# A change to a kernel

A Trainium2 kernel in raw Bass. Each change is traced through the code before it is run; then its result is given, and at the end why.

## The inputs

From the reference program:

~~~python
kernel_name = 'mk_seq_postln_d1_jaxref_r4_92fd38'
_drawn_inputs = setup_inputs
def setup_inputs(seed: int=0):
    np.random.seed(seed)
    _w = jnp.asarray
    def _L0_attn_setup():
        import jax, jax.numpy as jnp
        import numpy as np
        EMBED_DIM = 256
        PROJ_DIM = 64
        key = jax.random.key(seed)
        kx, kq, kk = jax.random.split(key, 3)
        x = jax.random.normal(kx, (8, 1024, EMBED_DIM), dtype=jnp.float32)
        scale = 1.0 / PROJ_DIM ** 0.5
        q_proj = jax.random.normal(kq, (EMBED_DIM, PROJ_DIM), dtype=jnp.float32) * scale
        k_proj = jax.random.normal(kk, (EMBED_DIM, PROJ_DIM), dtype=jnp.float32) * scale
        return {'x': x, 'q_proj': q_proj, 'k_proj': k_proj}
    _L0_attn_in = _L0_attn_setup()
    def _L0_ffn_setup():
        import jax, jax.numpy as jnp
        import numpy as np
        B, S, D, H, E, F, K = (2, 256, 256, 16, 8, 1024, 2)
        EPS = 1e-05
        def _layernorm(x, g, b):
            mu = jnp.mean(x, axis=-1, keepdims=True)
            var = jnp.mean(jnp.square(x - mu), axis=-1, keepdims=True)
            return (x - mu) * jax.lax.rsqrt(var + EPS) * g + b
        key = jax.random.key(seed)
        ks = jax.random.split(key, 12)
        w = lambda k, shape: jax.random.normal(k, shape, dtype=jnp.float32) * 0.02
        return {'x': jax.random.normal(ks[0], (B, S, D), dtype=jnp.float32), 'ln1_g': jnp.ones((D,), jnp.float32), 'ln1_b': jnp.zeros((D,), jnp.float32), 'ln2_g': jnp.ones((D,), jnp.float32), 'ln2_b': jnp.zeros((D,), jnp.float32), 'Wq': w(ks[1], (D, D)), 'Wk': w(ks[2], (D, D)), 'Wv': w(ks[3], (D, D)), 'Wo': w(ks[4], (D, D)), 'Wg': w(ks[5], (D, E)), 'W1': w(ks[6], (E, D, F)), 'b1': jnp.zeros((E, F), jnp.float32), 'W2': w(ks[7], (E, F, D)), 'b2': jnp.zeros((E, D), jnp.float32)}
    _L0_ffn_in = _L0_ffn_setup()
    _d = {'L0_attn_x': _L0_attn_in['x'], 'L0_attn_q_proj': _L0_attn_in['q_proj'], 'L0_attn_k_proj': _L0_attn_in['k_proj'], 'L0_ffn_ln1_g': _L0_ffn_in['ln1_g'], 'L0_ffn_ln1_b': _L0_ffn_in['ln1_b'], 'L0_ffn_ln2_g': _L0_ffn_in['ln2_g'], 'L0_ffn_ln2_b': _L0_ffn_in['ln2_b'], 'L0_ffn_Wq': _L0_ffn_in['Wq'], 'L0_ffn_Wk': _L0_ffn_in['Wk'], 'L0_ffn_Wv': _L0_ffn_in['Wv'], 'L0_ffn_Wo': _L0_ffn_in['Wo'], 'L0_ffn_Wg': _L0_ffn_in['Wg'], 'L0_ffn_W1': _L0_ffn_in['W1'], 'L0_ffn_b1': _L0_ffn_in['b1'], 'L0_ffn_W2': _L0_ffn_in['W2'], 'L0_ffn_b2': _L0_ffn_in['b2']}
    _x0 = _d['L0_attn_x']
    _d['L0_attn_x'] = jax.random.normal(jax.random.fold_in(jax.random.key(seed), 1), (1, 4096, 256), dtype=_x0.dtype)
    del _x0
    return _d
def setup_inputs(seed=0):
    import zlib
    import numpy as np
    out = dict(_drawn_inputs(seed))
    spreads = {'L0_ffn_ln1_g': (1.0, 0.6),
     'L0_ffn_ln1_b': (0.0, 0.8),
     'L0_ffn_ln2_g': (1.0, 0.6),
     'L0_ffn_ln2_b': (0.0, 0.409),
     'L0_ffn_b1': (0.0, 0.618),
     'L0_ffn_b2': (0.0, 0.1)}
    factors = {'L0_ffn_Wq': 8.0, 'L0_ffn_Wk': 8.0}
    for name, (base, spread) in spreads.items():
        noise = np.random.default_rng([zlib.crc32(name.encode()), seed]).standard_normal(out[name].shape)
        drawn = base * np.exp(spread * noise) if base else spread * noise
        out[name] = jnp.asarray(drawn.astype(out[name].dtype))
    for name, factor in factors.items():
        out[name] = (out[name] * factor).astype(out[name].dtype)
    return out
~~~

## The kernel

This version passes the check below. Parts that the changes do not touch are left out, as marked.

~~~python
import concourse.bass as bass
from concourse import mybir
from concourse.alu_op_type import AluOpType as ALU
from contextlib import ExitStack
F32 = mybir.dt.float32
F32R = mybir.dt.float32r
BF16 = mybir.dt.bfloat16
F16 = mybir.dt.float16
U32 = mybir.dt.uint32
I32 = mybir.dt.int32
ACT = mybir.ActivationFunctionType
AX = mybir.AxisListType
ds = bass.ds
P = 128
TOKENS, D = 4096, 256
HALVES = D // P
TILES = TOKENS // P
CHUNK = 512
CHUNKS = TOKENS // CHUNK
TPC = CHUNK // P
PROJ = 64
HEADS, DH = 16, 16
# ... lines 23 to 35 left out
O_COLS = DH + 1
HALF = CHUNK // 2
SIDE = TOKENS // 2
UNITS = SIDE // P
KCH = SIDE // CHUNK
PAIR = 2 * CHUNKS
RING = HEADS * CHUNKS
Q_BUFS = 4
LEAD = 2
SQ = 32
# ... lines 46 to 49 left out
VISITS = ((0, 0, CHUNK),) + tuple((p, lo, lo + HALF) for p in range(1, UNITS // 2) for lo in (0, HALF))
SLOTS = tuple(range(10, 25))
COPY_SLOT, TURN_SLOT = 8, 10
RELU_PAIRS = (1, 3)
FINISH_SLOTS = (0, 2)
RING_BLOCKS = 2 * UNITS + 1
TURN_BLOCK = 2 * TURN_SLOT + 2
# ... lines 57 to 61 left out
    return max(n for n, (pair, lo, hi) in enumerate(VISITS) if pair == t // 2)
class Chain:
    def __init__(self, eng, sem):
        self.eng, self.sem, self.base, self.n = eng, sem, 0, 0
    def enter(self, it, per):
        self.outer, self.per, self.before = self.base, per, self.n
        self.base, self.n = self.base + self.n + it * per, 0
    def leave(self, rounds):
        assert self.n == self.per, (self.n, self.per)
        self.base, self.n = self.outer, self.before + self.per * rounds
# ... lines 72 to 76 left out
def linear_attention(nc, dram, keep):
    with ExitStack() as ctx:
        def sb(name, shape, dt=F32):
            return ctx.enter_context(nc.sbuf_tensor(name, shape, dt))
        def ps(name, shape, dt=F32):
            return ctx.enter_context(nc.psum_tensor(name, shape, dt))
        def sem(name):
            return ctx.enter_context(nc.semaphore(name))
        x_all, v_all, ident = keep["x_all"], keep["v_all"], keep["ident"]
# ... lines 86 to 134 left out
        block = ctx.enter_context(nc.Block())
        def per_chunk(eng, body):
            with eng.Fori(0, CHUNKS // 2 - 1) as it:
                for b in range(2):
                    body(eng.snap(it * 2 + b), b, True)
# ... lines 140 to 142 left out
        def _(sp):
            sp.dma_start(proj_q[:, :, :], dram["q_proj"].rearrange("(j p) e -> p j e", p=P)).then_inc(proj_in, 16)
            sp.dma_start(proj_k[:, :, :], dram["k_proj"].rearrange("(j p) e -> p j e", p=P)).then_inc(proj_in, 16)
            with sp.Fori(0, CHUNKS // 2) as it:
                for b in range(2):
                    c = it * 2 + b
                    sp.wait_ge(x_in_free, c + 1)
                    sp.dma_start(x_in[:, b, :, :], x_chunks[ds(c, 1), :, :, :].rearrange("a p t d -> (a p) t d")
# ... lines 151 to 156 left out
            sp.sem_inc(parts_free, 2)
            with sp.Fori(0, CHUNKS // 2) as it:
                for b in range(2):
                    c = it * 2 + b
                    for s in range(2):
                        sp.wait_ge(low_ready, c * 5 + (s + 6))
                        dst = dram["qs"][:, P * s:P * s + P, ds(c * CHUNK, CHUNK)]
                        sp.dma_start(dst.rearrange("n p t -> p n t"), parts[:, b, s, :, :].bitcast(F32)
                                     ).then_inc(parts_out[b], 16)
                    for s in range(2):
                        sp.wait_ge(low_ready, c * 5 + (s + 8))
                        for n in range(PARTS):
                            dst = dram["ks"][n, P * s:P * s + P, :, ds(c * HALF, HALF)]
# ... lines 170 to 172 left out
                    for j in range(HALVES):
                        dst = dram["kd"][:, P * j:P * j + P, ds(c * HALF, HALF)]
# ... lines 175 to 177 left out
                    sp.sem_inc(parts_free, 1)
# ... lines 179 to 182 left out
        def _(pool):
            nc.gpsimd.memset(ident[:, :], 0.0).then_inc(consts_set, 1)
            nc.gpsimd.memset(kv[:, :], 0.0).then_inc(consts_set, 1)
            pool.wait_ge(consts_set, 2)
            nc.gpsimd.affine_select(out=ident[:, :], in_=ident[:, :], compare_op=ALU.not_equal, fill=1.0,
# ... lines 188 to 192 left out
        def _(pe):
            pe.sem_inc(x_in_free, 2)
            pe.wait_ge(consts_set, 4)
            pe.wait_ge(proj_in, 32)
            def turn_x(c, b):
                pe.wait_ge(x_in_full[b], (c + (2 - b)) * 8)
                for j in range(HALVES):
                    for t in range(TPC):
                        last = nc.tensor.transpose(tr_ps[:, j, P * t:P * t + P], x_in[:, b, t, P * j:P * j + P],
                                                   ident[:, :])
                last.then_inc(xT_in_psum, 1)
            def features(c, b, more):
# ... lines 205 to 213 left out
                if more:
# ... lines 215 to 221 left out
                pe.sem_inc(x_in_free, 1)
            turn_x(0, 0)
            per_chunk(pe, features)
            with pe.Fori(0, CHUNKS // 2) as it:
# ... lines 226 to 235 left out
            def turn(c, b):
                pe.wait_ge(hn_ready, c + 1)
                for j in range(HALVES):
                    for t in range(TPC):
                        last = nc.tensor.transpose(tr_ps[:, j, P * t:P * t + P], hn[:, b, t, P * j:P * j + P], ident[:, :])
                last.then_inc(hnT_in_psum, 1)
            def project(c, b, more):
# ... lines 243 to 250 left out
                for t in range(TPC):
# ... lines 252 to 256 left out
                    if t == 1 and more:
                        turn(c + 1, 1 - b)
            turn(0, 0)
            per_chunk(pe, project)
        @block.scalar
        def _(act):
            act.preload_act_table(ACT.Exp)
            with act.Fori(0, CHUNKS // 2) as it:
                for b in range(2):
# ... lines 266 to 271 left out
                    nc.scalar.activation(q_feat[:, ds(c * CHUNK, CHUNK)], qf_ps, ACT.Exp).then_inc(feat_ready, 1)
            act.wait_ge(feat_ready, 2 * CHUNKS)
            act.sem_inc(num_in_psum, 2)
            with act.Fori(0, CHUNKS // 2) as it:
                for b in range(2):
                    c = it * 2 + b
                    act.wait_ge(num_in_psum, c + 1)
                    nc.scalar.activation(q_here[:, b, :], q_feat[:, ds(c * CHUNK, CHUNK)], ACT.Copy
# ... lines 280 to 286 left out
            act.sem_inc(v_copied, 2)
# ... lines 288 to 292 left out
            def split(c, b, more):
                act.wait_ge(parts_free, c + 1)
                for s in range(4):
                    act.wait_ge(qk_in_psum, c * 4 + (s + 1))
                    nc.scalar.activation(parts[:, b, s, 0, :], qk_ps[:, s, :], ACT.Copy,
                                         scale=(DH ** -0.5 if s < 2 else 1.0)).then_inc(high_ready, 1)
                act.wait_ge(diff_ready, c + 1)
                nc.scalar.activation(parts[:, b, 4, 0, :], k_diff[:, :, :], ACT.Copy).then_inc(high_ready, 1)
                if more:
                    gain_and_bias(c + 1, 1 - b)
                for n in range(2):
                    act.wait_ge(v_in_psum, c * 2 + (n + 1))
                    nc.scalar.activation(v_all[:, ds(c * TPC + 2 * n, 2), :], v_ps[:, 2 * n:2 * n + 2, :],
# ... lines 306 to 309 left out
        def _(dve):
            ch = Chain(dve, dve_chain)
            dve.wait_ge(consts_set, 4)
            with dve.Fori(0, CHUNKS) as c:
                dve.wait_ge(kv_in_psum, c + 1)
                nc.vector.tensor_tensor(kv[:, 0:D], kv[:, 0:D], kv_ps, ALU.add).then_inc(kv_added, 1)
                dve.wait_ge(kv_added, c + 1)
            dve.wait_ge(x_all_full, 16)
            dve.sem_inc(y_ready, 2 * TPC)
            def tile(c, t):
                return x_all[:, ds(c * TPC + t, 1), :].rearrange("p a d -> p (a d)")
            def keep_rows(c):
# ... lines 322 to 325 left out
                ch.inc(nc.vector.tensor_scalar(stats[:, ds(c * TPC * 6, TPC * 6)], stats_here[:, :], 1.0, None, ALU.mult))
                ch.inc(nc.vector.tensor_scalar(x_all[:, ds(c * TPC, TPC), :], y_here[:, :, :], 1.0, None, ALU.mult))
                ch.wait()
            def reciprocal_std(n):
# ... lines 330 to 332 left out
                nc.vector.tensor_scalar(std[:, :], mean_var[:, :, 1], EPS, None, ALU.add).then_inc(var_ready, 1)
# ... lines 334 to 336 left out
            with dve.Fori(0, CHUNKS // 2) as it:
                ch.enter(it, 2 * (2 + 2 * TPC + 2))
                for b in range(2):
                    c = it * 2 + b
                    dve.wait_ge(num_in_psum, c + 3)
                    ch.inc(nc.vector.tensor_scalar(z[:, :], num_ps[:, b, :, D], Z_EPS, None, ALU.add))
# ... lines 343 to 345 left out
                    for t in range(TPC):
                        ch.inc(nc.vector.scalar_tensor_tensor(y_here[:, t, :], num_ps[:, b, t, 0:D], z[:, t:t + 1],
                                                              tile(c, t), ALU.mult, ALU.add))
                    keep_rows(c)
                    dve.sem_inc(y_ready, TPC)
                ch.leave(CHUNKS // 2)
            reciprocal_std(0)
            with dve.Fori(0, CHUNKS) as c:
                ch.enter(c, 2 * TPC + 2)
                for t in range(TPC):
                    ch.inc(nc.vector.tensor_scalar(
                        y_here[:, t, :], tile(c, t), mean_var[:, ds(c * TPC + t, 1), 0], rstd[:, ds(c * TPC + t, 1)],
                        ALU.subtract, ALU.mult))
# ... lines 359 to 361 left out
            dve.sem_inc(x1_ready, 1)
            dve.sem_inc(low_ready, 5)
            def normalize(c, b):
                for t in range(TPC):
                    last = nc.vector.tensor_scalar(
                        hn[:, b, t, :], tile(c, t), mean_var[:, ds(c * TPC + t, 1), 0], rstd[:, ds(c * TPC + t, 1)],
                        ALU.subtract, ALU.mult)
                last.then_inc(hn_ready, 1)
            def split(c, b, more):
                for s in range(4):
                    if s == 2:
                        dve.wait_ge(high_ready, c * 5 + 4)
                        nc.vector.tensor_scalar(k_diff[:, :, :], qk_ps[:, 2:4, HALF:CHUNK], 1.0, None, ALU.mult
# ... lines 375 to 379 left out
                    nc.vector.scalar_tensor_tensor(parts[:, b, s, 1, :], qk_ps[:, s, :], DH ** -0.5 if s < 2 else 1.0,
                                                   parts[:, b, s, 0, :].bitcast(F32), ALU.mult, ALU.subtract
# ... lines 382 to 386 left out
                if more:
                    normalize(c + 1, 1 - b)
            normalize(0, 0)
            per_chunk(dve, split)
def softmax_attention(nc, dram, keep):
    with ExitStack() as ctx:
        def sb(name, shape, dt=F32):
            return ctx.enter_context(nc.sbuf_tensor(name, shape, dt))
        def ps(name, shape, dt=F32):
            return ctx.enter_context(nc.psum_tensor(name, shape, dt))
        def sem(name):
            return ctx.enter_context(nc.semaphore(name))
        v_all, ident = keep["v_all"], keep["ident"]
        q_stage = sb("q_stage", [TOP_ROW + AROWS, Q_BUFS * CHUNK], F32R)
# ... lines 401 to 407 stand in the diff
        excess = sb("excess", [P, CHUNK])
        unit_max = sb("unit_max", [P, 2, TPC, 2 * KCH])
        tile_max = sb("tile_max", [P, TPC])
# ... lines 411 to 422 stand in the diff
        m_done, m_read, excess_ready = sem("m_done"), sem("m_read"), sem("excess_ready")
# ... lines 424 to 432 stand in the diff
            def load_head(h, par):
                for side, at in ((0, 0), (1, TOP_ROW)):
                    for n, part in enumerate(K_PARTS):
                        sp.dma_start(k_ring[at + DH * n:at + DH * n + DH, ds(par, 1), :].bitcast(F32).rearrange("r a k -> r (a k)"),
                                     dram["ks"][part, ds(h * DH, DH), side, :]).then_inc(head_in, 16)
                for n, part in enumerate(K_PARTS):
                    sp.dma_start(kd_ring[DH * n:DH * n + DH, ds(par, 1), :].bitcast(F32).rearrange("r a k -> r (a k)"),
                                 dram["kd"][part, ds(h * DH, DH), :]).then_inc(head_in, 16)
            def load_q(h, qc, buf):
                for at in (0, TOP_ROW):
                    for n, part in enumerate(Q_PARTS):
                        sp.dma_start(q_stage[at + DH * n:at + DH * n + DH, ds(buf * CHUNK, CHUNK)].bitcast(F32),
                                     dram["qs"][part, ds(h * DH, DH), ds(qc * CHUNK, CHUNK)]).then_inc(q_in, 16)
            def rows(n, buf):
                sp.wait_ge(max_ready, n + 1)
                for at in (0, TOP_ROW):
                    for r in range(MROWS):
                        row = q_stage[at + SROWS + r:at + SROWS + r + 1, ds(buf * CHUNK, CHUNK)].bitcast(F32)
# ... lines 451 to 469 stand in the diff
                    n = qc + LEAD + 1
                    load_q(sp.snap(h + n // CHUNKS), n % CHUNKS, n % Q_BUFS)
                if ahead:
# ... lines 473 to 507 stand in the diff
                pool.sem_inc(v_ready, 1)
            def split_max(n):
                pool.wait_ge(max_ready, n)
                pool.wait_ge(tile_max_done, n + 1)
                nc.gpsimd.tensor_tensor(neg_max[:, :], no_max[:, :], tile_max[:, :], ALU.subtract).then_inc(max_split, 1)
                nc.gpsimd.tensor_tensor(max_parts[:, 0, 0:TPC], no_max[:, :], tile_max[:, :], ALU.subtract).then_inc(max_split, 1)
# ... lines 514 to 522 stand in the diff
            pool.wait_ge(tile_max_done, 1)
            nc.gpsimd.tensor_tensor(neg_max[:, :], no_max[:, :], tile_max[:, :], ALU.subtract).then_inc(max_split, 1)
            nc.gpsimd.tensor_tensor(max_parts[:, 0, 0:TPC], no_max[:, :], tile_max[:, :], ALU.subtract).then_inc(max_split, 1)
# ... lines 526 to 532 stand in the diff
                    h = pair * 2 + par
# ... lines 534 to 546 stand in the diff
                    pe.wait_ge(head_in, (it * 2 + (c // CHUNKS + 1)) * HEAD_DMAS)
            def max_pair(it, c, t):
                par, buf = c % PAIR // CHUNKS, c % Q_BUFS
                col = buf * CHUNK + P * (t // KCH)
                key = CHUNK * (t % KCH)
                for k, at in enumerate((0, TOP_ROW)):
                    b = block_of(t, k)
                    past = [r for r in RELU_PAIRS if block_of(r, 0) in (b - 3, b - 3 + RING_BLOCKS)]
                    if past and c * RING_BLOCKS + b > 2:
                        done = sum(r < t for r in RELU_PAIRS)
                        pe.wait_ge(excess_ready, it * (PAIR * len(RELU_PAIRS)) + (c * len(RELU_PAIRS) + done))
                    elif c * RING_BLOCKS + b > 2:
                        pe.wait_ge(m_read, it * (PAIR * RING_BLOCKS) + (c * RING_BLOCKS + b - 2))
                    ring = kd_ring if k == 0 and t in RELU_PAIRS else k_ring
                    nc.tensor.matmul(m_ps[:, b % 3, :], q_stage[at:at + SROWS, col:col + P],
                                     ring[at:at + SROWS, par, key:key + CHUNK], start=True, stop=True).then_inc(m_done, 1)
            def scores(it, c, t):
                par, buf = c % PAIR // CHUNKS, c % Q_BUFS
                if c * UNITS + t > 1:
                    pe.wait_ge(exp_done, it * (PAIR * UNITS) + (c * UNITS + t - 1))
                for k, at in enumerate((0, TOP_ROW)):
                    last = nc.tensor.matmul(s_ps[:, t % 2, k, :], k_ring[at:at + AROWS, par, P * t:P * t + P],
                                            q_stage[at:at + AROWS, buf * CHUNK:buf * CHUNK + CHUNK], start=True, stop=True)
                last.then_inc(s_done, 1)
            def values(it, c, visit):
                par, i = c % PAIR // CHUNKS, it * PAIR + c
                if visit == 0 and c > 0:
                    pe.wait_ge(o_copied, i)
                if visit == 0 and c % CHUNKS == 0:
                    pe.wait_ge(v_ready, it * 2 + (c // CHUNKS + 1))
                pair, lo, hi = VISITS[visit]
                for t in (2 * pair, 2 * pair + 1):
                    for k in range(2):
                        at = SQ * (2 * (t % 2) + k)
                        last = nc.tensor.matmul(o_ps[at:at + SQ, lo:hi], v_here[:, par, first_tile(t) + 2 * k, :],
# ... lines 582 to 594 stand in the diff
                pe.wait_ge(rows_in, (it * PAIR + (c + 1)) * ROW_DMAS)
                for t in range(UNITS):
                    scores(it, c, t)
                    if ahead:
                        max_pair(it, c + LEAD, t)
                    for visit, slot in enumerate(SLOTS):
                        if slot == t:
# ... lines 602 to 609 stand in the diff
                    max_pair(0, n, t)
            chunk(0, 0, True)
            for it in range(HEADS // 2 - 1):
                for c in range(1, PAIR + 1):
                    chunk(it, c, True)
            for c in range(1, PAIR):
                chunk(HEADS // 2 - 1, c, c + LEAD < PAIR)
            pe.wait_ge(exp_done, RING * UNITS)
# ... lines 618 to 624 stand in the diff
            def excess_pair(n, t):
                act.wait_ge(m_done, n * (2 * UNITS) + (2 * t + 1))
# ... lines 627 to 632 stand in the diff
                    if ahead and t in RELU_PAIRS:
                        excess_pair(i + LEAD, t)
                    act.wait_ge(s_done, i * UNITS + (t + 1))
                    if not first:
                        act.wait_ge(pv_done, i * len(VISITS) + (visit_of(t) + 1 - len(VISITS)))
                    nc.scalar.activation(probs[:, t, :, :], s_ps[:, t % 2, :, :], ACT.Exp).then_inc(exp_done, 1)
                    if t == COPY_SLOT and not first:
                        copy_o(i)
            for n in range(LEAD):
                for t in RELU_PAIRS:
                    excess_pair(n, t)
            chunk(0, True, first=True)
            with act.Fori(1, RING - LEAD) as i:
                chunk(i, True)
            for i in range(RING - LEAD, RING):
                chunk(i, False)
            copy_o(RING)
        @block.vector
        def _(dve):
            nc.vector.memset(unit_max[:, :, :, :], LEAST).then_inc(unit_set, 1)
            nc.vector.memset(no_max[:, :], 0.0).then_inc(unit_set, 1)
            nc.vector.memset(max_parts[:, :, :].bitcast(F32), 0.0).then_inc(unit_set, 1)
            dve.wait_ge(unit_set, 3)
            def pair(n, t, b, skip):
                qt, j = t // KCH, t % KCH
                if t in RELU_PAIRS:
                    dve.wait_ge(excess_ready, n * len(RELU_PAIRS) + (RELU_PAIRS.index(t) + 1))
                    dve.wait_ge(m_done, n * (2 * UNITS) + (2 * t + 2))
                    dve.sem_inc(dve_passed, 1)
                    nc.vector.tensor_tensor_reduce(excess[:, :], m_ps[:, block_of(t, 1) % 3, :], excess[:, :], 1.0, LEAST,
                                                   ALU.add, ALU.max, unit_max[:, b, qt, 2 * j:2 * j + 1]
                                                   ).then_inc(m_read, 2 + skip)
                    return
                for k in range(2):
# ... lines 667 to 678 stand in the diff
                    nc.vector.tensor_reduce(tile_max[:, :], unit_max[:, b, :, :], AX.X, ALU.max).then_inc(tile_max_done, 1)
                if step == 1:
# ... lines 681 to 714 stand in the diff
    ch.wait()
    nc.vector.tensor_scalar(std[:, :], mean_var[:, :, 1], EPS, None, ALU.add).then_inc(var_ready, 1)
    dve.wait_ge(std_ready, n + 1)
    ch.inc(nc.vector.reciprocal(rstd[:, :], std[:, :]))
    ch.wait()
def output_projection(nc, dram, keep):
    with ExitStack() as ctx:
        def sb(name, shape, dt=F32):
            return ctx.enter_context(nc.sbuf_tensor(name, shape, dt))
        def sem(name):
            return ctx.enter_context(nc.semaphore(name))
        x1, x2, ident = keep["x_all"], keep["v_all"], keep["ident"]
# ... lines 727 to 732 left out
        of_head = sb("of_head", [P, CHUNKS, HEADS, DH])
        banks = ctx.enter_context(nc.psum_tensor("banks_o", [P, 8, CHUNK], F32))
# ... lines 735 to 741 left out
        block = ctx.enter_context(nc.Block())
        @block.sync
        def _(sp):
            sp.dma_start(z_in[:, :], dram["z"]).then_inc(z_full, 16)
            sp.dma_start(w_o[:, :, :], dram["Wo"].rearrange("(j p) e -> p j e", p=P)).then_inc(wo_in, 16)
            for c in range(CHUNKS):
                if c >= 2:
                    sp.wait_ge(chunk_in[c % 2], c // 2 * 48)
                for j in range(HALVES):
                    src = dram["ctx"][c, HEADS // 2 * j:HEADS // 2 * j + HEADS // 2, :, :]
# ... lines 752 to 754 left out
        def _(act):
            act.preload_act_table(ACT.Copy)
            for c in range(CHUNKS):
                nc.scalar.activation(of_head[:, c, :, :],
                                     ident[:, c:HEADS * CHUNKS:CHUNKS].unsqueeze(2).to_broadcast([P, HEADS, DH]), ACT.Copy
                                     ).then_inc(picks_made, 1)
        @block.tensor
        def _(pe):
            def spread(c):
# ... lines 764 to 768 left out
                for j in range(HALVES):
                    heads = of_head[:, c, HEADS // 2 * j:HEADS // 2 * j + HEADS // 2, :].rearrange("p h d -> p (h d)")
# ... lines 771 to 786 left out
        def _(pool):
            for c in range(CHUNKS):
                pool.wait_ge(x2_ready, c + 1)
                own = slice(TPC * c, TPC * c + TPC)
                nc.gpsimd.tensor_tensor(x1[:, own, :], x1[:, own, :], x2[:, own, :], ALU.add).then_inc(x1_added, 1)
        @block.vector
        def _(dve):
            dve.wait_ge(z_full, 16)
            nc.vector.reciprocal(z_inv[:, :], z_in[:, :]).then_inc(z_ready, 1)
            def scale(c):
# ... lines 797 to 800 left out
                for j in range(HALVES):
                    nc.vector.tensor_tensor(headsT[:, c % 2, j, :], ctxT[:, c, j, :], z_ps[:, c % 2, j, :], ALU.mult
                                            ).then_inc(headsT_ready, 1)
            scale(0)
            for c in range(CHUNKS):
# ... lines 806 to 808 left out
                nc.vector.tensor_tensor(x2[:, TPC * c:TPC * c + TPC, :], att_ps[:, c % 2, :, :],
                                        x1[:, TPC * c:TPC * c + TPC, :], ALU.add).then_inc(x2_ready, 1)
# ... lines 811 to 813 left out
def routing(nc, dram, keep):
    with ExitStack() as ctx:
        def sb(name, shape, dt=F32):
            return ctx.enter_context(nc.sbuf_tensor(name, shape, dt))
        def sem(name):
            return ctx.enter_context(nc.semaphore(name))
        x2, ident, stats = keep["v_all"], keep["ident"], keep["stats"]
# ... lines 821 to 833 left out
        pair = sb("pair", [P, TILES])
        zeros = sb("zero_rows", [P, TPC, D])
        banks = ctx.enter_context(nc.psum_tensor("banks_r", [P, 6, CHUNK], F32))
# ... lines 837 to 845 left out
        block = ctx.enter_context(nc.Block())
        @block.sync
        def _(sp):
            sp.dma_start(w_g[:, :, :], dram["Wg"].rearrange("(j p) e -> p j e", p=P)).then_inc(router_in, 16)
            sp.wait_ge(zeros_set, 1)
            with sp.Fori(0, SLOT_TILES + 1) as j:
                sp.dma_start(dram["slots"][ds(j * CHUNK, CHUNK), :].rearrange("(t p) d -> p t d", p=P), zeros[:, :, :]
# ... lines 853 to 889 left out
        def _(pe):
            pe.wait_ge(router_in, 16)
            def turn(c):
# ... lines 893 to 895 left out
                for j in range(HALVES):
                    for t in range(TPC):
                        last = nc.tensor.transpose(tr_ps[:, c % 2, j, P * t:P * t + P],
                                                   hn[:, c % 2, t, P * j:P * j + P], ident[:, :])
                last.then_inc(turned, 1)
            turn(0)
            for c in range(CHUNKS):
                if c + 1 < CHUNKS:
                    turn(c + 1)
# ... lines 905 to 914 left out
        def _(dve):
# ... lines 916 to 920 left out
            for c in range(CHUNKS):
# ... lines 922 to 924 left out
                for t in range(TPC):
                    at = TPC * c + t
                    last = nc.vector.tensor_scalar(hn[:, c % 2, t, :], x2[:, at, :], mean_var[:, at, 0:1], rstd[:, at:at + 1],
                                                   ALU.subtract, ALU.mult)
# ... lines 929 to 935 left out
            do(nc.vector.tensor_reduce(total[:, :], prob[:, :, :], AX.X, ALU.add))
            do(nc.vector.reciprocal(total[:, :], total[:, :]))
            do(nc.vector.tensor_tensor(prob[:, :, :], prob[:, :, :], total[:, :].unsqueeze(2).to_broadcast(wide),
                                       ALU.mult))
# ... lines 940 to 944 left out
            do(nc.vector.tensor_tensor(pair[:, :], top[:, :, 0], top[:, :, 1], ALU.add))
            do(nc.vector.reciprocal(pair[:, :], pair[:, :]))
            ch.inc(nc.vector.tensor_scalar(chosen_at[:, :, :], top_at[:, :, 0:TOP], 1.0, None, ALU.mult))
            do(nc.vector.tensor_tensor(chosen_share[:, :, :], top[:, :, 0:TOP],
                                       pair[:, :].unsqueeze(2).to_broadcast([P, TILES, TOP]), ALU.mult))
def dispatch(nc, dram, keep):
    with ExitStack() as ctx:
        def sb(name, shape, dt=F32):
            return ctx.enter_context(nc.sbuf_tensor(name, shape, dt))
        def sem(name):
            return ctx.enter_context(nc.semaphore(name))
# ... lines 956 to 976 left out
        counts_ps = ctx.enter_context(nc.psum_tensor("counts_ps", [P, 2, CHUNK], F32))
# ... lines 978 to 983 left out
        block = ctx.enter_context(nc.Block())
        @block.sync
        def _(sp):
            sp.wait_ge(slots_ready, 1)
            e = sp.value_load(tile_expert[0:1, 0:1], min_val=0, max_val=EXPERTS - 1)
            sp.dma_start(w1_in[:, :, :], dram["W1"][ds(e, 1), :, :].rearrange("a (j p) f -> p (a j) f", p=P)
                         ).then_inc(w_in, 16)
            sp.dma_start(w2_in[:, :, :], dram["W2"][ds(e, 1), :, :].rearrange("a (p t) d -> (a p) t d", t=FT)
# ... lines 992 to 1016 left out
        def _(dve):
# ... lines 1018 to 1027 left out
            nc.vector.tensor_tensor(both[:, :, :], picks[:, 0, :, :], picks[:, 1, :, :], ALU.add).then_inc(both_ready, 1)
            dve.wait_ge(counted, 2)
            ch.inc(nc.vector.tensor_scalar(totals[:, :, :], total_ps, 1.0, None, ALU.mult))
            do(nc.vector.tensor_scalar(sums[:, 0, :, :], total_ps, 1.0, None, ALU.mult))
            now, far = 0, 1
            while far < TILES:
                ch.inc(nc.vector.tensor_scalar(sums[:, 1 - now, 0:far, :], sums[:, now, 0:far, :], 1.0, None, ALU.mult))
                do(nc.vector.tensor_tensor(sums[:, 1 - now, far:TILES, :], sums[:, now, far:TILES, :],
                                           sums[:, now, 0:TILES - far, :], ALU.add))
                now, far = 1 - now, far * 2
            do(nc.vector.tensor_tensor(rank[:, :, :], sums[:, now, :, :], totals[:, :, :], ALU.subtract))
            do(nc.vector.tensor_tensor(rank[:, :, :], rank[:, :, :], within_ps, ALU.add))
            do(nc.vector.tensor_scalar(starts[:, :], count[:, 0:EXPERTS], float(CHUNK), None, ALU.mult))
# ... lines 1041 to 1043 left out
            do(nc.vector.tensor_reduce(tiles_of[:, :], table[:, :, :], AX.X, ALU.add))
            do(nc.vector.tensor_tensor(table[:, :, :], experts_row.to_broadcast(square),
                                       count[:, 0:EXPERTS].unsqueeze(2).to_broadcast(square), ALU.is_le))
            do(nc.vector.tensor_tensor(table[:, :, :], table[:, :, :], tiles_of[:, :].unsqueeze(1).to_broadcast(square),
                                       ALU.mult))
            do(nc.vector.tensor_reduce(tile_end[:, :], table[:, :, :], AX.X, ALU.add))
            do(nc.vector.tensor_tensor(base[:, :], tile_end[:, :], tiles_of[:, :], ALU.subtract))
            do(nc.vector.tensor_scalar(base[:, :], base[:, :], float(CHUNK), None, ALU.mult))
# ... lines 1052 to 1061 left out
            dve.sem_inc(slots_ready, 1)
# ... lines 1063 to 1072 left out
def experts(nc, dram, keep):
    with ExitStack() as ctx:
        def sb(name, shape, dt=F32):
            return ctx.enter_context(nc.sbuf_tensor(name, shape, dt))
        def sem(name):
            return ctx.enter_context(nc.semaphore(name))
        ident, tile_expert = keep["ident"], keep["tile_expert"]
# ... lines 1080 to 1119 left out
        def _(sp):
            def load_rows(j, b):
                sp.wait_ge(rows_used, j + 1)
                sp.sem_inc(sync_passed, 1)
                sp.dma_start(rows[:, b, :, :], dram["slots"][ds(j * CHUNK, CHUNK), :].rearrange("(t p) d -> p t d", p=P)
                             ).then_inc(rows_full[b], 16)
            def load_bias(j, b):
                sp.wait_ge(y_read, j * 2 + 2)
                sp.sem_inc(sync_passed, 1)
# ... lines 1129 to 1131 left out
                sp.dma_start(b2_here[:, b, :], dram["b2"][ds(e, 1), :].to_broadcast([P, D])).then_inc(bias_full[b], 16)
            def load(j, b, first):
# ... lines 1134 to 1138 left out
                sp.sem_inc(sync_passed, 1)
# ... lines 1140 to 1143 left out
                sp.sem_inc(sync_passed, 1)
# ... lines 1145 to 1152 left out
        def _(pool):
# ... lines 1154 to 1159 left out
            def split(j, b, first):
                if first:
                    pool.sem_inc(w_ready, W_OPS)
                    pool.sem_inc(w1_split, 1)
                    pool.sem_inc(w2_split, 1)
# ... lines 1165 to 1177 left out
                pool.sem_inc(w1_split, 1)
                pool.wait_ge(hidden_used, j * FT + (4 - FT))
                pool.wait_ge(w2_full, j * 16)
                nc.gpsimd.tensor_tensor(w2_high[:, b, :, :], w2_in[:, :, :],
                                        zero[:, :].unsqueeze(2).to_broadcast([P, FT, D]), ALU.add).then_inc(w_ready, 1)
# ... lines 1183 to 1186 left out
                pool.sem_inc(w2_split, 1)
            per_tile(split)(pool)
        @block.tensor
        def _(pe):
            pe.sem_inc(ups_done, 2)
            pe.sem_inc(hidden_used, 4)
            pe.sem_inc(rows_used, 2)
            def turn(j, b):
# ... lines 1195 to 1218 left out
            def tile(j, b, first):
                pe.wait_ge(w_ready, j * W_OPS + 6)
                pe.wait_ge(m_ready, j + 1)
                pe.sem_inc(rows_used, 1)
# ... lines 1223 to 1231 left out
                pe.sem_inc(ups_done, 1)
# ... lines 1233 to 1237 left out
        def _(act):
            act.preload_act_table(ACT.Gelu_apprx_tanh)
            act.sem_inc(low_done, 2)
            act.sem_inc(y_read, 4)
# ... lines 1242 to 1249 left out
            def store(j):
                act.wait_ge(y_read, j * 2 + 6)
                act.dma_start(dram["y_slots"][ds(j * CHUNK, CHUNK), :].rearrange("(t p) d -> p t d", p=P), y_out[:, :, :]
                              ).then_inc(stored, 16)
            def tile(j, b, first):
                act.wait_ge(bias_full[b], nth(j, b) * 2)
                for f in range(FT):
# ... lines 1257 to 1267 left out
                    if f == FT - 1 and not first:
                        act.wait_ge(stored, j * 16)
                        act.sem_inc(y_free, 1)
# ... lines 1271 to 1275 left out
        def _(dve):
# ... lines 1277 to 1296 left out
            dve.sem_inc(y_free, 1)
# ... lines 1298 to 1300 left out
def combine(nc, dram, keep):
    with ExitStack() as ctx:
        def sb(name, shape, dt=F32):
            return ctx.enter_context(nc.sbuf_tensor(name, shape, dt))
        def sem(name):
            return ctx.enter_context(nc.semaphore(name))
# ... lines 1307 to 1337 left out
        def _(dve):
            ch = Chain(dve, dve_chain)
            def finish(c):
# ... lines 1341 to 1351 left out
            for c in range(CHUNKS):
# ... lines 1353 to 1371 left out
                nc.vector.tensor_scalar(std[:, b, :], mean_var[:, :, 1], EPS, None, ALU.add).then_inc(var_ready, 1)
# ... lines 1373 to 1380 left out
def program(nc, dram):
    def left(stack, name, shape, dt=F32):
        return stack.enter_context(nc.sbuf_tensor(name, shape, dt))
    def right(stack, name, shape, dt=F32):
        return stack.enter_context(nc.sbuf_tensor(name, shape, dt, side="right"))
# ... lines 1386 to 1417 left out
def kernel(**inputs):
# ... lines 1419 to 1422 left out
    arrays, dram = {}, {}
# ... lines 1424 to 1426 left out
        dram[name] = nc.dram_tensor("in_" + name, a.shape, F32, kind="ExternalInput").ap()
# ... lines 1428 to 1430 left out
    dram["ctx"] = nc.dram_tensor("ctx_dram", (CHUNKS, HEADS, DH, CHUNK), F32).ap()
    dram["z"] = nc.dram_tensor("z_dram", (HEADS * CHUNKS, CHUNK), F32).ap()
    dram["x1"] = nc.dram_tensor("x1_dram", (P, TILES, D), F32).ap()
# ... lines 1434 to 1439 left out
~~~

## The check

Each version is built for the chip and then run in the instruction-level simulator with its race detector on. The run must end, and the outputs must be finite and agree with the reference within bounds. A version can fail by a data race, a semaphore race, a deadlock, NaN or inf, wrong values, a read of memory that it has not written, or a refusal by the build. The simulator fills memory that was never written with NaN and refuses most reads of bytes that still belong to an earlier tile. The race detector takes semaphore waits and drains, with what follows from them, as order. Queue order serves between TensorE's matmuls and transposes, except in the row-tile case below; on another engine it does not order a compute instruction's write after an earlier compute instruction's read, whatever the distance. It also counts as data races, when nothing orders them, two engines on one PSUM bank and 32-partition quadrant, reads included; two matmuls from different row tiles of one tiling mode into one bank and quadrant; and two Pool instructions in which different Q7 cores both read or both write the same 16 partitions, the cores being counted from each operand's start partition. A wait on an engine's compute instruction covers its earlier compute instructions. Most reads of SBUF or PSUM bytes last written under another tensor's name are refused, padding included.

## Change 1, to the kernel above

~~~diff
--- before.py
+++ after.py
@@ -401,7 +401,6 @@
         k_ring = sb("k_ring", [TOP_ROW + AROWS, 2, SIDE], F32R)
         kd_ring = sb("kd_ring", [SROWS, 2, SIDE], F32R)
         v_here = sb("v_here", [P, 2, TILES, SQ])
-        gather = sb("gather", [P, SQ])
         probs = sb("probs", [P, UNITS, 2, CHUNK])
         no_max = sb("no_max", [P, TPC])
         neg_max = sb("neg_max", [P, TPC])
@@ -411,12 +410,12 @@
         max_parts = sb("max_parts", [P, MROWS, SQ], F32R)
         max_turned = sb("max_turned", [P, MROWS, SQ])
         o_here = sb("o_here", [P, CHUNK])
-        ctx_stage = sb("ctx_stage", [P, 2, P])
+        o_groups = sb("o_groups", [O_COLS, P // SQ - 1, CHUNK])
+        ctx_stage = sb("ctx_stage", [O_COLS, CHUNK])
         s_ps = ps("s_ps", [P, 2, 2, CHUNK])
         m_ps = ps("m_ps", [P, 3, CHUNK])
         o_ps = ps("o_ps", [P, CHUNK])
-        ones_set, v_consts, gather_chain, gather_ready = (
-            sem("ones_set"), sem("v_consts"), sem("gather_chain"), sem("gather_ready"))
+        ones_set, v_consts = sem("ones_set"), sem("v_consts")
         head_in, q_in = sem("head_in"), sem("q_in")
         v_ready, v_chain = sem("v_ready"), sem("v_chain")
         s_done, exp_done, pv_done = sem("s_done"), sem("exp_done"), sem("pv_done")
@@ -424,9 +423,9 @@
         unit_set, tile_max_done, max_split, max_ready = (
             sem("unit_set"), sem("tile_max_done"), sem("max_split"), sem("max_ready"))
         rows_in = sem("rows_in")
-        o_copied, o_turned = sem("o_copied"), sem("o_turned")
+        o_copied, o_aligned, o_added, o_summed = sem("o_copied"), sem("o_aligned"), sem("o_added"), sem("o_summed")
         dve_passed, pool_passed = sem("dve_passed"), sem("pool_passed")
-        ctx_out = [sem("ctx_out0"), sem("ctx_out1")]
+        ctx_out = sem("ctx_out")
         block = ctx.enter_context(nc.Block())
         @block.sync
         def _(sp):
@@ -451,19 +450,22 @@
                         row = row.rearrange("a (t b n) -> a t b n", t=TPC, b=P // SQ)
                         for b in range(P // SQ):
                             sp.dma_start(row[:, :, b, :], max_turned[SQ * b:SQ * b + TPC, r, :]).then_inc(rows_in, 16)
-            def store(n, b, h, qc):
-                sp.wait_ge(m_read, n * RING_BLOCKS + ((LEAD + 1) * RING_BLOCKS + TURN_BLOCK + 1))
-                for t in range(TPC):
-                    sp.dma_start(dram["ctx"][ds(qc, 1), ds(h, 1), :, P * t:P * t + P].rearrange("a b c x -> (a b c) x"),
-                                 ctx_stage[SQ * t:SQ * t + DH, b, :]).then_inc(ctx_out[b], 16)
-                sp.dma_start(dram["z"][ds(h * CHUNKS + qc, 1), :].rearrange("a (t x) -> (a t) x", t=TPC),
-                             ctx_stage[DH:P:SQ, b, :]).then_inc(ctx_out[b], 16)
+            def align(n):
+                sp.wait_ge(o_copied, n + 1)
+                for g in range(1, P // SQ):
+                    sp.dma_start(o_groups[:, g - 1, :], o_here[SQ * g:SQ * g + O_COLS, :]).then_inc(o_aligned, 16)
+            def store(n, h, qc):
+                sp.wait_ge(o_summed, n + 2)
+                sp.dma_start(dram["ctx"][ds(qc, 1), ds(h, 1), :, :].rearrange("a b c x -> (a b c) x"),
+                             ctx_stage[0:DH, :]).then_inc(ctx_out, 16)
+                sp.dma_start(dram["z"][ds(h * CHUNKS + qc, 1), :], ctx_stage[DH:O_COLS, :]).then_inc(ctx_out, 16)
+            sp.sem_inc(ctx_out, 2 * 16)
             sp.wait_ge(ones_set, 1)
             load_head(sp.snap(0), sp.snap(0))
             for i in range(LEAD + 1):
                 load_q(sp.snap(0), i, i)
             rows(0, 0)
-            def chunk(h, qc, loads=True, more=True, ahead=True, before=True):
+            def chunk(h, qc, loads=True, more=True, ahead=True, before=2):
                 i = sp.snap(h * CHUNKS + qc)
                 if loads:
                     sp.wait_ge(s_done, i * UNITS + 1)
@@ -473,35 +475,30 @@
                     rows(i + 1, (qc + 1) % Q_BUFS)
                 if more and qc == 0:
                     load_head(sp.snap(h + 1), sp.snap((h + 1) & 1))
-                if before:
-                    store(i - 1, 1 - qc % 2, sp.snap(h - 1) if qc == 0 else h, (qc - 1) % CHUNKS)
+                if before >= 2:
+                    store(i - 2, sp.snap(h - 1) if qc < 2 else h, (qc - 2) % CHUNKS)
+                if before >= 1:
+                    align(i - 1)
             for qc in range(CHUNKS):
-                chunk(sp.snap(0), qc, before=qc > 0)
+                chunk(sp.snap(0), qc, before=qc)
             with sp.Fori(1, HEADS - 1) as h:
                 for qc in range(CHUNKS):
                     chunk(h, qc)
             for qc in range(CHUNKS):
                 chunk(sp.snap(HEADS - 1), qc, loads=qc + LEAD + 1 < CHUNKS, more=False, ahead=qc + 1 < CHUNKS)
-            store(RING - 1, 1, sp.snap(HEADS - 1), CHUNKS - 1)
-            for b in range(2):
-                sp.wait_ge(ctx_out[b], 16 * (TPC + 1) * (RING // 2))
+            store(RING - 2, sp.snap(HEADS - 1), CHUNKS - 2)
+            align(RING - 1)
+            store(RING - 1, sp.snap(HEADS - 1), CHUNKS - 1)
+            sp.wait_ge(ctx_out, 2 * 16 * (RING + 1))
         @block.gpsimd
         def _(pool):
             ch = Chain(pool, v_chain)
             nc.gpsimd.memset(k_ring[:, :, :].bitcast(F32), 1.0).then_inc(ones_set, 1)
             nc.gpsimd.memset(v_here[:, :, :, :], 0.0).then_inc(v_consts, 1)
-            nc.gpsimd.memset(gather[:, :], 0.0).then_inc(v_consts, 1)
+            pool.wait_ge(v_consts, 1)
+            nc.gpsimd.memset(v_here[:, :, :, DH:O_COLS], 1.0).then_inc(v_consts, 1)
             pool.wait_ge(v_consts, 2)
-            nc.gpsimd.memset(v_here[:, :, :, DH:O_COLS], 1.0).then_inc(v_consts, 1)
-            nc.gpsimd.tensor_tensor(gather[:, 0:O_COLS], ident[:, 0:O_COLS], ident[:, SQ:SQ + O_COLS], ALU.add
-                                    ).then_inc(gather_chain, 1)
-            for n in range(2, P // SQ):
-                pool.wait_ge(gather_chain, n - 1)
-                nc.gpsimd.tensor_tensor(gather[:, 0:O_COLS], gather[:, 0:O_COLS], ident[:, SQ * n:SQ * n + O_COLS], ALU.add
-                                        ).then_inc(gather_chain, 1)
-            pool.wait_ge(gather_chain, P // SQ - 1)
-            pool.wait_ge(v_consts, 3)
-            pool.sem_inc(gather_ready, 1)
+            pool.sem_inc(o_summed, 1)
             def copy_v(h, par):
                 ch.inc(nc.gpsimd.tensor_copy(v_here[:, par, :, 0:DH], v_all[:, :, ds(h * DH, DH)]))
                 ch.wait()
@@ -514,9 +511,18 @@
                 pool.wait_ge(max_split, n * 3 + 2)
                 nc.gpsimd.tensor_tensor(max_parts[:, 1, 0:TPC], neg_max[:, :], max_parts[:, 0, 0:TPC].bitcast(F32), ALU.subtract
                                         ).then_inc(max_split, 1)
-            def split_maxima(lo, hi):
+            def sum_o(n):
+                pool.wait_ge(o_aligned, n * (16 * (P // SQ - 1)) + 16 * (P // SQ - 1))
+                pool.wait_ge(ctx_out, n * (2 * 16) + 2 * 16)
+                nc.gpsimd.tensor_tensor(ctx_stage[:, :], o_here[0:O_COLS, :], o_groups[:, 0, :], ALU.add).then_inc(o_added, 1)
+                pool.wait_ge(o_added, n * 2 + 1)
+                nc.gpsimd.tensor_tensor(ctx_stage[:, :], ctx_stage[:, :], o_groups[:, 1, :], ALU.add).then_inc(o_added, 1)
+                pool.wait_ge(o_added, n * 2 + 2)
+                nc.gpsimd.tensor_tensor(ctx_stage[:, :], ctx_stage[:, :], o_groups[:, 2, :], ALU.add).then_inc(o_summed, 1)
+            def split_and_sum(lo, hi):
                 with pool.Fori(lo, hi) as i:
-                    split_max(i + 1)
+                    split_max(i + 2)
+                    sum_o(i)
             for h in range(2):
                 copy_v(h, h)
             pool.wait_ge(unit_set, 3)
@@ -526,7 +532,8 @@
             pool.wait_ge(max_split, 2)
             nc.gpsimd.tensor_tensor(max_parts[:, 1, 0:TPC], neg_max[:, :], max_parts[:, 0, 0:TPC].bitcast(F32), ALU.subtract
                                     ).then_inc(max_split, 1)
-            split_maxima(0, CHUNKS + 1)
+            split_max(1)
+            split_and_sum(0, CHUNKS - 1)
             with pool.Fori(0, HEADS // 2 - 1) as pair:
                 ch.enter(pair, 2)
                 for par in range(2):
@@ -534,13 +541,16 @@
                     pool.wait_ge(pv_done, (h + 1) * (CHUNKS * len(VISITS)))
                     pool.sem_inc(pool_passed, 1)
                     copy_v(h + 2, par)
-                    with pool.Fori(1, CHUNKS + 1) as qc:
-                        split_max(pool.snap((h + 1) * CHUNKS + qc + 1))
+                    with pool.Fori(0, CHUNKS) as qc:
+                        i = pool.snap((h + 1) * CHUNKS + qc)
+                        split_max(i + 1)
+                        sum_o(i - 1)
                 ch.leave(HEADS // 2 - 1)
-            split_maxima((HEADS - 1) * CHUNKS + 1, RING - 1)
+            split_and_sum((HEADS - 1) * CHUNKS - 1, RING - 2)
+            for n in (RING - 2, RING - 1):
+                sum_o(pool.snap(n))
         @block.tensor
         def _(pe):
-            pe.wait_ge(gather_ready, 1)
             def load_waits(it, c):
                 pe.wait_ge(q_in, (it * PAIR + max(c + 1, LEAD + 1)) * Q_DMAS)
                 if c % CHUNKS == 0:
@@ -582,13 +592,6 @@
                                                 probs[:, t, k, lo:hi], start=(pair == 0), stop=(pair == UNITS // 2 - 1),
                                                 skip_group_check=True)
                 last.then_inc(pv_done, 1)
-            def turn_o(it, c):
-                pe.wait_ge(o_copied, it * PAIR + c)
-                pe.wait_ge(m_read, it * (PAIR * RING_BLOCKS) + ((c + LEAD) * RING_BLOCKS + TURN_BLOCK - 2))
-                for t in range(TPC):
-                    last = nc.tensor.matmul(m_ps[SQ * t:SQ * t + SQ, TURN_BLOCK % 3, 0:P], gather[:, :],
-                                            o_here[:, P * t:P * t + P], start=True, stop=True)
-                last.then_inc(o_turned, 1)
             def chunk(it, c, ahead):
                 if ahead:
                     load_waits(it, c + LEAD)
@@ -602,8 +605,6 @@
                             values(it, c, visit)
                         if slot == t + UNITS and c > 0:
                             values(it, c - 1, visit)
-                    if t == TURN_SLOT and c > 0:
-                        turn_o(it, c)
             for n in range(LEAD):
                 load_waits(0, n)
                 for t in range(UNITS):
@@ -618,7 +619,6 @@
             for visit, slot in enumerate(SLOTS):
                 if slot >= UNITS:
                     values(HEADS // 2 - 1, PAIR - 1, visit)
-            turn_o(HEADS // 2 - 1, PAIR)
         @block.scalar
         def _(act):
             act.preload_act_table(ACT.Exp)
@@ -627,6 +627,7 @@
                 nc.scalar.activation(excess[:, :], m_ps[:, block_of(t, 0) % 3, :], ACT.Relu).then_inc(excess_ready, 1)
             def copy_o(i):
                 act.wait_ge(pv_done, i * len(VISITS))
+                act.wait_ge(o_summed, i)
                 nc.scalar.activation(o_here[:, :], o_ps[:, :], ACT.Copy).then_inc(o_copied, 1)
             def chunk(i, ahead, first=False):
                 for t in range(UNITS):
@@ -667,12 +668,6 @@
                     dve.wait_ge(m_done, n * (2 * UNITS) + (2 * t + k + 1))
                     nc.vector.tensor_reduce(unit_max[:, b, qt, 2 * j + k:2 * j + k + 1], m_ps[:, block_of(t, k) % 3, :],
                                             AX.X, ALU.max).then_inc(m_read, 1 + skip * k)
-            def copy_ctx(i, b, stores):
-                dve.wait_ge(o_turned, i)
-                if stores is not None:
-                    dve.wait_ge(ctx_out[b], stores * (16 * (TPC + 1)))
-                nc.vector.tensor_scalar(ctx_stage[:, b, :], m_ps[:, TURN_BLOCK % 3, 0:P], 1.0, None, ALU.mult
-                                        ).then_inc(m_read, 1)
             def finish_max(n, b, step):
                 if step == 0:
                     dve.wait_ge(m_read, n * RING_BLOCKS + RING_BLOCKS)
@@ -681,34 +676,20 @@
                     dve.wait_ge(max_split, n * 3 + 3)
                     nc.vector.transpose(max_turned[:, :, :].rearrange("p r n -> p (r n)"),
                                         max_parts[:, :, :].bitcast(F32).rearrange("p r n -> p (r n)")).then_inc(max_ready, 1)
-            def chunk(n, b, ahead=True, finish=True, turn=True, stores=None):
+            def chunk(n, b, ahead=True, finish=True):
                 for t in range(UNITS):
                     if ahead:
-                        pair(n, t, b, 1 if t == TURN_SLOT and not turn else 0)
-                    if t == TURN_SLOT and turn:
-                        if not ahead:
-                            dve.wait_ge(m_read, n * RING_BLOCKS)
-                            dve.sem_inc(m_read, TURN_BLOCK)
-                        copy_ctx(n - LEAD, 1 - b, stores)
-                        if not ahead:
-                            dve.wait_ge(m_read, n * RING_BLOCKS + TURN_BLOCK + 1)
-                            dve.sem_inc(m_read, RING_BLOCKS - 1 - TURN_BLOCK)
+                        pair(n, t, b, 1 if t == TURN_SLOT else 0)
                     if finish and not ahead and t == FINISH_SLOTS[0]:
                         dve.wait_ge(rows_in, (RING - 1) * ROW_DMAS)
                     if finish and t in FINISH_SLOTS:
                         finish_max(n - 1, 1 - b, FINISH_SLOTS.index(t))
-            chunk(0, 0, finish=False, turn=False)
-            chunk(1, 1, turn=False)
-            chunk(2, 0, turn=False)
-            chunk(3, 1)
-            chunk(4, 0)
-            chunk(5, 1, stores=1)
-            with dve.Fori(3, RING // 2) as it:
+            chunk(0, 0, finish=False)
+            chunk(1, 1)
+            with dve.Fori(1, RING // 2) as it:
                 for b in range(2):
-                    chunk(dve.snap(it * 2 + b), b, stores=it + (b - 2))
-            chunk(RING, 0, ahead=False, stores=RING // 2 - 2)
-            chunk(RING + 1, 1, ahead=False, finish=False, stores=RING // 2 - 1)
-            chunk(RING + 2, 0, ahead=False, finish=False, stores=RING // 2 - 1)
+                    chunk(dve.snap(it * 2 + b), b)
+            chunk(RING, 0, ahead=False)
 def row_statistics(nc, dve, ch, stats, mean_var, std, rstd, var_ready, std_ready, n):
     for t in range(TILES):
         ch.inc(nc.vector.bn_aggr(mean_var[:, t, :], stats[:, 6 * t:6 * t + 6]))
~~~

### Trace

**Step 1. Hunks in order.**
- Buffers: `gather` goes. `ctx_stage` becomes [17, 512], `o_groups` [17, 3, 512] is new. `gather_chain`, `gather_ready`, `o_turned` go. `o_aligned`, `o_added`, `o_summed` come, and `ctx_out` becomes one semaphore.
- SP: `align(n)` copies groups 1..3 of `o_here` to partitions 0..16. `store(n)` waits on `o_summed`. `before` becomes a count, and the tail is rewritten.
- Pool: the gather set-up goes and `sum_o` is added. The bounds and order of the `split_max` calls change around `copy_v`.
- PE: `turn_o` and its calls go.
- ACT: `copy_o` also waits `o_summed >= i`.
- DVE: `copy_ctx` goes. `pair` at `TURN_SLOT` always skips block 22. The chunk list is shortened.

**Step 2. Legality of the new operands.** The Pool adds use `o_here[0:O_COLS, :]`, `o_groups[:, g, :]` and `ctx_stage[:, :]`, all SBUF, all starting at partition 0, all [17, 512]. The cores therefore agree between operands. The alignment DMAs go from [17, 512] to [17, 512], inside both tensors. Who writes the bytes? `copy_o` writes all 128 rows of `o_here`, and each `align` fills every byte of `o_groups`. Nothing is read unwritten.

**Step 3. Can `o_groups` or `o_here` be overwritten early?** `copy_o(i)` waits `o_summed >= i`. With the initial increment of 1, the value i means that sums 0..i-2 are done. `copy_o(3)` thus waits for sum 1, which followed the full `o_aligned` count of `align(1)`. So reads of `o_here` by DMA and by Pool both precede the write. `align(n)` waits `o_copied >= n + 1`, behind `copy_o(n + 1)`, hence behind sum n-1; that orders `o_groups`.

**Step 4. Counts for `ctx_stage`.** `sum_o(n)` waits `ctx_out` at 32n + 32: 32 for n = 0 from `sp.sem_inc(ctx_out, 2 * 16)`, 64 for n = 1 after both DMAs of store 0. Store n waits `o_summed >= n + 2`, that is sum n done, so no later DMA can help to meet an earlier wait. `o_added` takes 2 per sum against 2n+1 and 2n+2. The last wait is 32·129 = 4128 = 32 + 128·32. The Trainium skill's DMA page advises a DMA semaphore that is 0 at first DMA use; here it is 32. Every wait is an exact total from serialised producers, but the advice leaves a small doubt about the build.

**Step 5. PSUM ring without block 22.** With 16 units, `RING_BLOCKS` = 33 and `TURN_BLOCK` = 22. DVE adds 1 for block 20 and 2 for block 21, so `m_read` goes from 21 to 23 in the chunk. PE's wait for block 23 is 21, and the earlier user of its bank is block 20. For block 24 the wait is 22, met once block 21 is read. Totals remain 33 per chunk. These counts hold.

**Step 6. SP order.** Chunk i runs `rows(i+1)`, `store(i-2)`, `align(i-1)`. For qc = 0 the store goes to head h-1, column 6; for qc = 1, column 7; for qc = 2, head h, column 0. Head 0 gives nothing, then align 0, then store 0 with align 1. The tail covers store 126, align 127, store 127. `align(i-1)` needs `copy_o(i)`, which needs sum i-2, whose inputs came from SP chunk i-1. No cycle here.

**Step 7. Pool sequence.** Split 0 stands alone, then `split_max(1)`. `split_and_sum(0, 7)` gives splits 2..8 and sums 0..6. The pair loop at h = 0 then gives splits 9..16 and sums 7..14; at h = 13, splits 113..120 and sums 111..118. The tail loop gives splits 121..127 and sums 119..125, then sums 126 and 127. Coverage is complete.

What precedes the pair loop has moved, though. The old `split_maxima(0, CHUNKS + 1)` ran splits 1..9 before the wait `pool.wait_ge(pv_done, (h + 1) * (CHUNKS * len(VISITS)))`. Now split 9 comes after it. Does anything leading to that `pv_done` value need split 9?

**Step 8. What the wait asks.** `VISITS` has 1 + 7·2 = 15 entries, so at h = 0 the wait is for 120, every visit of chunks 0..7. `SLOTS` is 10..24. Slots 16..24 of chunk 7 are issued in PE chunk 8 under `if slot == t + UNITS and c > 0`, at t = 0..8. The 120th increment therefore comes from t = 8 of PE chunk 8.

**Step 9. Walk PE chunk 8.** It first waits for rows 0..8. `rows(8)` needs `max_ready` 9, hence split 8, which Pool did before its wait, so PE enters. At each t it issues `scores`, then `max_pair(0, 10, t)`, then the visits.

DVE in chunk n = 10 does `pair` for t = 0 and `finish_max(9)` step 0, then pairs 1 and 2. At t = 2 comes step 1: `dve.wait_ge(max_split, n * 3 + 3)` with n = 9, which is 30. Splits 0..8 give 27. The other three increments are in split 9. DVE stops with blocks 0..5 of the chunk read, so `m_read` = 330 + 6 = 336.

PE at t = 3: blocks 6 and 7 need 334 and 335, met. At t = 4: block 8 needs 336, met. Block 9 follows relu block 6 and waits on `excess_ready`, which ACT supplies on its own from `m_done`. At t = 5: block 10 waits for `m_read` ≥ 330 + 8 = 338, which needs pair 3 of DVE. PE stops there, before the visit of slot 21. (`block_of` is left out; the read order and its use in the relu test fit 2t + k below the turn slot.)

**Step 10. Close the circle.** Slots 21..24 of chunk 7 are not issued, so `pv_done` stays at 105 + 5 = 110 < 120. Pool waits for 120, DVE for Pool's split 9, PE for DVE's reads. Can anything else raise one of these? `max_split` is raised only on Pool, `pv_done` only on PE, `m_read` only on DVE. PE executes in program order, so the later visits cannot pass the wait. It holds on every schedule.

In the earlier order split 9 preceded the wait. The next one, split 10, is needed only in DVE chunk 11, fed by PE chunk 9, after the 120th visit.

**Step 11. Remaining places.** `finish_max` still has its order after the row DMAs: DVE's pair of chunk n waits `m_done`, behind PE's `rows_in` wait of chunk n-2. The removal of `gather_ready` leaves PE free of the memsets, but `v_ready` and `head_in` still gate `v_here` and `k_ring`. No race appears.

**Step 12. Weighing.** The new buffers and semaphores are consistently ordered. The certain fault is the three-way wait at PE chunk 8, slot 5, met early in the run and without dependence on timing. The non-zero `ctx_out` before its first DMA is a lesser doubt. The forecast is a hang.

Verdict before the run: it deadlocks (chance of passing: 4 in 100).

### Result

The version deadlocked.

~~~text
DeadlockException: Deadlock detected!
simulate(): machine quiescent with 41 timeline(s) still parked — deadlock:
  core 0 I-1737: parked on SemWait { wait: SyncWait { sync_type: semaphore, id: 150, ant_name: Some("max_ready"), wait_mode: sem_ge_reg, wait_value: None, wait_reg: Some("SP_tmp_1734") }, receive_overhead_ns: 0 }
  core 0 I-25247: parked on SemWait { wait: SyncWait { sync_type: semaphore, id: 141, ant_name: Some("s_done"), wait_mode: sem_ge_reg, wait_value: None, wait_reg: Some("Activation_tmp_25243") }, receive_overhead_ns: 4 }
  core 0 I-2527: parked on SemWait { wait: SyncWait { sync_type: semaphore, id: 143, ant_name: Some("pv_done"), wait_mode: sem_ge_reg, wait_value: None, wait_reg: Some("Pool_tmp_2524") }, receive_overhead_ns: 8 }
  core 0 I-25597: parked on SemWait { wait: SyncWait { sync_type: semaphore, id: 149, ant_name: Some("max_split"), wait_mode: sem_ge_reg, wait_value: None, wait_reg: Some("DVE_tmp_25594") }, receive_overhead_ns: 7 }
  core 0 I-4264: parked on SemWait { wait: SyncWait { sync_type: semaphore, id: 145, ant_name: Some("m_read"), wait_mode: sem_ge_imm, wait_value: Some(338), wait_reg: None }, receive_overhead_ns: 29 }
[cut]
~~~

## Trying a fix

Steps 7 to 10 found this circle: Pool parks on `pv_done` (wanted 120), DVE on `max_split` (wanted 30, from split 9), PE on `m_read` 338, the message's printed value. Split 9 must precede Pool's wait; each later head's first split needs the same.

~~~diff
--- before.py
+++ after.py
@@ -522,6 +522,6 @@
             def split_and_sum(lo, hi):
                 with pool.Fori(lo, hi) as i:
-                    split_max(i + 2)
                     sum_o(i)
+                    split_max(i + 3)
             for h in range(2):
                 copy_v(h, h)
@@ -534,4 +534,5 @@
                                     ).then_inc(max_split, 1)
             split_max(1)
+            split_max(2)
             split_and_sum(0, CHUNKS - 1)
             with pool.Fori(0, HEADS // 2 - 1) as pair:
@@ -544,9 +545,9 @@
                     with pool.Fori(0, CHUNKS) as qc:
                         i = pool.snap((h + 1) * CHUNKS + qc)
-                        split_max(i + 1)
                         sum_o(i - 1)
+                        split_max(i + 2)
                 ch.leave(HEADS // 2 - 1)
-            split_and_sum((HEADS - 1) * CHUNKS - 1, RING - 2)
-            for n in (RING - 2, RING - 1):
+            split_and_sum((HEADS - 1) * CHUNKS - 1, RING - 3)
+            for n in range(RING - 3, RING):
                 sum_o(pool.snap(n))
         @block.tensor
~~~

Pool now ends with split 9 before its first `pv_done` wait and with split 17 before the second; sum 7, which needs all 120 visits, stays behind the wait. Splits run 1..9, 10..121, 122..127 and sums 0..6, 7..118, 119..127, each once. Split i+2 still precedes sum i, so SP's rows and alignments keep their order. The remaining risk is a race that the early hang hid; the counts recounted give none. Chance of passing: 88 in 100.

The patched version passed the check.

The patched version passed, so the run confirms that split 9 before the `pv_done` wait opens the circle; it was not run on a chip. The patch cures the fault: it moves the loop boundaries by one split, keeps split i+2 ahead of sum i, and gives up no part of the change. The three hunks were tested only together, so the tail's new bounds are not proven alone.

## Why change 1 failed

The deciding rule comes from the code: each of the three waits precedes, on its own engine, the increment that another waits for, so no schedule can open the circle. Before the change `split_maxima(0, CHUNKS + 1)` protected these lines, since it ran up to split 9, two splits beyond head 0. A chip would hang too: the Trainium skill's page on debugging hangs lists unsatisfiable semaphore waits as a cause.

The trace in hindsight. The forecast was right, and steps 7 to 9 decided it.

Step 10 is false in one number: "`pv_done` stays at 105 + 5 = 110". Chunk 7 issues slots 10 to 15 in its own chunk and 16 to 20 in chunk 8, which makes 11, so the value is 116. The four missing visits still keep it below 120.

Step 9 rested on the left-out `block_of`; the printed wait value agrees with its guess. The doubt of step 4 about a non-zero `ctx_out` is settled for build and simulator, since the patched version keeps `sp.sem_inc(ctx_out, 2 * 16)` and passed. It is open for the chip.

To carry over. When a change shifts how many iterations of a producer loop run before a blocking wait on the same engine, take the first iteration that now falls behind the wait. Then check whether the awaited count can be reached without it, through lookahead of other engines such as `LEAD`.
